# A change to a kernel

A Trainium2 kernel in raw Bass. Each change is traced through the code before it is run; then its result is given, and at the end why.

## The inputs

From the reference program:

~~~python
kernel_name = 'mk_conv_seq_d2_conv_nhwc512_r2_5fb94e'
~~~

The reference program's inputs, by name, type and shape:

~~~text
x: float32 [4, 32, 32, 256]
L0_conv_ln_g: float32 [256]
L0_conv_ln_b: float32 [256]
L0_conv_wq: float32 [256, 256]
L0_conv_bq: float32 [256]
L0_conv_wv: float32 [256, 256]
L0_conv_bv: float32 [256]
L0_conv_dw_w: float32 [256, 1, 7, 7]
L0_conv_dw_b: float32 [256]
L0_conv_pw_w: float32 [2, 256, 1, 1]
L0_conv_mq_w: float32 [256, 256]
L0_conv_mq_b: float32 [256]
L0_conv_mk_w: float32 [256, 256]
L0_conv_mk_b: float32 [256]
L0_conv_mv_w: float32 [256, 256]
L0_conv_mv_b: float32 [256]
L0_conv_mo_w: float32 [256, 256]
L0_conv_mo_b: float32 [256]
L0_conv_mlp_w: float32 [256, 256]
L0_conv_mlp_b: float32 [256]
L1_conv_w_theta: float32 [256, 32]
L1_conv_b_theta: float32 [32]
L1_conv_w_phi: float32 [256, 32]
L1_conv_b_phi: float32 [32]
L1_conv_w_g: float32 [256, 128]
L1_conv_b_g: float32 [128]
L1_conv_w_o: float32 [128, 256]
L1_conv_b_o: float32 [256]
L1_conv_sigma: float32 []
~~~

## The kernel

This version passes the check below. Parts that the changes do not touch are left out, as marked.

~~~python
from contextlib import ExitStack
import numpy as np
import concourse.bass as bass
from concourse import mybir
F32 = mybir.dt.float32
F32R = mybir.dt.float32r
I32 = mybir.dt.int32
ALU = mybir.AluOpType
ACT = mybir.ActivationFunctionType
AX = mybir.AxisListType
P = 128
B, H, W, C = 4, 32, 32, 256
HW = H * W
NT = HW // P
CB = C // P
R, KS = 2, 7
HG_, WG_ = H // R, W // R
S_ = HG_ * WG_
NH = 8
HD = C // NH
HQ = P // HD
NHG = NH // HQ
NJ = HW // C
C8, C2 = C // 8, C // 2
EPS = 1e-5
PADW = W + 2 * (KS // 2)
PLANE = 20
CROWS = HG_ + 2
UNITS = NHG * NJ
# ... lines 30 to 36 stand in the diff
K_XP = K_REF + 2 * S_
K_YP = K_XP + 1
K_M32 = K_YP + NT
K_N = K_M32 + 32
def shape_constants():
# ... lines 42 to 47 left out
    k[:, K_REF + S_:K_REF + 2 * S_] = np.tile(ref_y, WG_)[None]
# ... lines 49 to 53 left out
class Signal:
    def __init__(self, sem, per, unit=1, credit=False):
        self.sem, self.per, self.unit = sem, per, unit
        self.start = per * unit if credit else 0
    def at(self, b, n):
        return b * (self.per * self.unit) + (self.start + n * self.unit)
# ... lines 60 to 62 left out
class Bank:
    def __init__(self, filled, drained, uses):
        self.filled, self.drained = filled, drained
        self.uses = {key: n for n, key in enumerate(uses)}
        assert len(self.uses) == len(uses)
    def full(self, b, key):
        return b * len(self.uses) + (self.uses[key] + 2)
    def empty(self, b, key):
        return b * len(self.uses) + (self.uses[key] + 1)
    def done(self, b, key):
        return b * len(self.uses) + (self.uses[key] + 2)
class Use:
    def __init__(self, tile, filled, drained, before):
        self.tile, self.filled, self.drained = tile, filled, drained
        self.empty = before + 1
        self.full = before + 2
        self.done = before + 2
class Ring:
    def __init__(self, tiles, filled, drained, prologue, body, epilogue):
        self.tiles, self.filled, self.drained = tiles, filled, drained
# ... lines 83 to 88 left out
    def use(self, key, b):
# ... lines 90 to 95 left out
        first, order = self.orders[name]
        at = first + order.index(key)
        k = at % n
        before = at // n if name == "prologue" else turn * self.per_turn + at // n
        return Use(self.tiles[k], self.filled[k], self.drained[k], before)
    def settled(self, key, b):
        n = len(self.tiles)
        u = self.use(key, b)
        k = [i for i in range(n) if self.tiles[i] is u.tile][0]
        if key in self.orders["prologue"][1]:
            before = 0 if isinstance(b, int) and b == 0 else (b - 1) * self.per_turn + self.ahead[k]
        else:
            before = b * self.per_turn + self.ahead[k]
        return Use(u.tile, u.filled, u.drained, before - 1)
def build(nc, a, out):
# ... lines 111 to 113 left out
    with ctx:
        def sb(name, shape, dt=F32):
            return ctx.enter_context(nc.sbuf_tensor(name, shape, dt))
        def sem(name):
            return ctx.enter_context(nc.semaphore(name))
# ... lines 119 to 121 left out
        wq = sb("wq", [P, CB, C])
# ... lines 123 to 131 left out
        bq_all = sb("bq_all", [P, 2, C])
# ... lines 133 to 148 left out
        xa = sb("xa", [P, NT, C])
        xln = sb("xln", [P, NT, C])
        hat = xln
        qpad = sb("qpad", [P, CB, 2, PLANE, PADW])
# ... lines 153 to 156 left out
        samp = sb("samp", [P, CB, C])
# ... lines 158 to 162 left out
        mv1 = sb("mv1", [P, NT, 2])
        rs1 = sb("rs1", [P, 4, NT])
        k_st = sb("k_st", [P, NH, S_], F32R)
        q_st = sb("q_st", [P, NH, HW], F32R)
        vh = sb("vh", [P, 2, C])
        mx = sb("mx", [P, 2, HQ])
        mx_hl = sb("mx_hl", [P, 2, 2, HQ], F32R)
# ... lines 170 to 175 stand in the diff
        zn = sb("zn", [P, 2, NJ, C])
        mid = zn
        st2 = sb("st2", [P, NT, 6])
        mv2 = sb("mv2", [P, NT, 2])
        rs2 = sb("rs2", [P, 2, 4, NJ])
        zt = sb("zt", [P, CB, HW])
# ... lines 182 to 198 left out
        ps_s = ctx.enter_context(nc.psum_tensor("ps_s", [P, 4, S_], F32))
        ps_t = ctx.enter_context(nc.psum_tensor("ps_t", [P, 4, S_], F32))
        ps_v = ctx.enter_context(nc.psum_tensor("ps_v", [P, 2, S_], F32))
        ps_d = [ctx.enter_context(nc.psum_tensor(f"ps_d{k}", [P, 2, S_], F32)) for k in range(3)]
        two = range(2)
        qimg = [[("qimg", cb, jp) for jp in two] for cb in range(CB)]
        qh = [[("qh", hg, jp) for jp in two] for hg in range(NHG)]
        conv = [("conv", cb) for cb in range(CB)]
        front_order = qimg[0] + qimg[1] + conv + [("off",)] + qh[0] + qh[1] + [("samp",), ("kh",), ("vh",)]
        def in_turn(front):
            def side(keys):
                return keys if front else []
            order = []
            for s in range(UNITS + 3):
                if 1 <= s <= UNITS:
                    order.append(("mxt", s - 1))
                order += side({QIMG_AT[0]: qimg[0], QIMG_AT[1]: qimg[1],
                               CONV_AT[0]: conv[0:1], CONV_AT[1]: conv[1:2]}.get(s, []))
            for cb in two:
                order += [("z", cb, jp) for jp in two]
                if cb == 0:
                    order += side([("off",)])
                order += side(qh[cb])
            for cb in two:
                order += [("znt", cb, k) for k in range(CB)]
                order += [("mlp", cb, jp) for jp in two]
            order += side([("samp",)])
            order += [("yt", cb, k) for cb in two for k in range(CB)]
# ... lines 227 to 233 left out
        ring = Ring(ps_d, [sem(f"dense{k}_filled") for k in range(3)], [sem(f"dense{k}_drained") for k in range(3)],
                    front_order, in_turn(True), in_turn(False))
        use = ring.use
        s_bank = Bank(sem("scores_filled"), sem("scores_drained"),
# ... lines 238 to 240 left out
        v_bank = Bank(sem("values_filled"), sem("values_drained"), list(range(UNITS)))
        signals = []
        def signal(name, per, unit=1, credit=False):
            s = Signal(sem(name), per, unit, credit)
            signals.append(s)
            return s
# ... lines 247 to 249 left out
        setup_pool = sem("setup_fills")
        minus_rows = sem("minus_rows")
        xa_in = signal("xa_in", 1, 16)
        xb_in = signal("xb_in", 1, 16)
# ... lines 254 to 260 stand in the diff
        conv_in = [signal(f"conv_in{cb}", 4, 16) for cb in range(CB)]
        tanh_done = signal("tanh_done", 1)
        pos_step = signal("pos_step", 3)
        hat_dist = signal("hat_dist", 1 + NT)
        hat_relu = signal("hat_relu", 2)
        hat_done = signal("hat_done", 1)
        k_hi_done = signal("k_hi_done", 1)
        k_in = signal("k_in", 3 * NHG, 16, credit=True)
        q_hi_done = signal("q_hi_done", NHG * 2)
        q_in = [signal(f"q_in{hg}", 3, 16, credit=True) for hg in range(NHG)]
# ... lines 271 to 276 stand in the diff
        rsqrt2 = signal("rsqrt2", 2 * RSQRT_STEPS, credit=True)
        zn_done = signal("zn_done", NT)
        gelu_done = signal("mlp_gelu", 4)
        y_done = signal("y_done", 2, credit=True)
        ybo_done = signal("ybo_done", 2)
        th_hi = signal("th_hi", 2)
        ph_step = signal("ph_step", 3)
# ... lines 284 to 343 left out
        def gate(eng, name):
            eng.sem_inc(gates[name], 1)
# ... lines 346 to 349 left out
        def _(sp):
# ... lines 351 to 363 left out
            def load_a(b):
# ... lines 365 to 369 left out
                sp.dma_start(xa[:], x_rows[b].rearrange("(t p) c -> p t c", p=P)).then_inc(xa_in.sem, 16)
            def load_b(b):
                k = ring.settled(("z", 1, 1), b)
                sp.wait_ge(k.drained, k.done)
                gate(sp, "sp")
                k = ring.settled(("z", 0, 1), b)
                sp.wait_ge(k.drained, k.done)
                gate(sp, "sp")
                sp.dma_start(xb[:], x_rows[b].rearrange("(k p j) c -> p k j c", k=2, j=NJ)).then_inc(xb_in.sem, 16)
            def stack_conv(b, cb):
                for jp in range(2):
                    k = use(("qimg", cb, jp), b)
                    sp.wait_ge(k.drained, k.done)
                    gate(sp, "sp")
                if cb:
                    k = use(("conv", 0), b)
                    sp.wait_ge(k.filled, k.full)
                    gate(sp, "sp")
                for g in range(4):
                    r0 = g // 2 + g % 2
                    sp.dma_start(cstack[32 * g:32 * g + 32].rearrange("c k r x -> c k (r x)"),
                                 qpad[:, cb, 1 - g % 2, r0:r0 + CROWS, :].rearrange("c r x -> c (r x)")
                                 ).then_inc(conv_in[cb].sem, 16)
            def stack_q(b, hg):
                k = use(("qh", hg, 1), b)
                sp.wait_ge(k.drained, k.done)
# ... lines 396 to 399 left out
            def stack_k(b):
                k = use(("kh",), b)
                sp.wait_ge(k.drained, k.done)
# ... lines 403 to 407 left out
            def max_row(b, u):
                hg, j = divmod(u, NJ)
                k = use(("mxt", u), b)
                sp.wait_ge(k.drained, k.done)
                gate(sp, "sp")
                sp.dma_start(q_st[96:98, hg * HQ:(hg + 1) * HQ, j * S_:(j + 1) * S_].bitcast(F32),
                             mx_t[:, u % 2, :].bitcast(F32)).then_inc(max_in[u % 2].sem, 16)
            def turn(b, nb):
                if nb is not None:
                    load_a(nb)
                load_b(b)
                for s in range(UNITS + 3):
                    if 1 <= s <= UNITS:
                        max_row(b, s - 1)
                    if nb is not None and s in QIMG_AT:
                        if s == QIMG_AT[0]:
                            stack_conv(nb, 0)
                    if nb is not None and s == CONV_AT[0]:
                        stack_conv(nb, 1)
                if nb is not None:
                    stack_q(nb, 0)
                    stack_q(nb, 1)
                    stack_k(nb)
                for lh in range(2):
                    k = use(("mxt1", lh), b)
                    sp.wait_ge(k.drained, k.done)
                    gate(sp, "sp")
                    sp.dma_start(th_st[96:98, lh * 512:(lh + 1) * 512].bitcast(F32),
                                 mx_t[:, lh, 0:P].bitcast(F32)).then_inc(max1_in[lh].sem, 16)
                for cb in range(2):
                    for jp in range(2):
                        k = use(("o", cb, jp), b)
                        sp.wait_ge(k.drained, k.done)
# ... lines 441 to 453 left out
        def _(pe):
# ... lines 455 to 487 left out
            def open_bank(key, b):
                k = use(key, b)
                pe.wait_ge(k.drained, k.empty)
                return k.tile
            def close_bank(key, b, ins):
                ins.then_inc(use(key, b).filled, 1)
            def read_by(key, b):
                k = use(key, b)
                pe.wait_ge(k.drained, k.done)
            def q_image(b, cb):
                for jp in range(2):
                    ps = open_bank(("qimg", cb, jp), b)
                    if cb == 0:
                        pe.wait_ge(xln_ready.sem, xln_ready.at(b, jp + 1))
                    for jj in range(2):
                        for kt in range(2):
                            t = 4 * jp + 2 * jj + kt
                            ins = pe.matmul(ps[:, jj, :], xln[:, t, cb * P:(cb + 1) * P], wq[:, kt, :],
                                            start=kt == 0, stop=kt == 1)
                    close_bank(("qimg", cb, jp), b, ins)
            def conv_part(b, cb, hi):
                if hi == 0:
                    open_bank(("conv", cb), b)
                    pe.wait_ge(conv_in[cb].sem, conv_in[cb].at(b, 4))
                ps = use(("conv", cb), b).tile
                for dx in range(KS):
                    for k in range(4):
# ... lines 515 to 544 left out
            def keys(b):
                ps = open_bank(("kh",), b)
                read_by(("samp",), b)
                for hg in range(NHG):
                    for st in range(2):
                        ins = pe.matmul(ps[:, hg, :], w_kh[:, st, hg * P:(hg + 1) * P], samp[:, st, :],
                                        start=st == 0, stop=st == 1)
                close_bank(("kh",), b, ins)
            def value_rows(b):
                ps = open_bank(("vh",), b)
                for rb in range(2):
                    for st in range(2):
# ... lines 557 to 574 stand in the diff
                for cb in range(2):
                    ins = pe.transpose(ps[0:2 * HQ, 0, cb * P:(cb + 1) * P],
                                       mx_hl[:, cb].rearrange("p a h -> p (a h)").bitcast(F32), ident)
                close_bank(("mxt", u), b, ins)
            def shifted(b, u, pr):
                hg, j = divmod(u, NJ)
                if pr == 0:
                    pe.wait_ge(max_in[u % 2].sem, max_in[u % 2].at(b, u // 2 + 1))
                pe.wait_ge(t_bank.drained, t_bank.empty(b, (u, pr)))
                for hh in range(2):
                    h = 2 * pr + hh
                    for mt in range(2):
                        ins = pe.matmul(ps_t[:, 2 * hh + mt, :], k_st[0:98, hg * HQ + h, mt * P:(mt + 1) * P],
                                        q_st[0:98, hg * HQ + h, j * S_:(j + 1) * S_], start=True, stop=True)
                ins.then_inc(t_bank.filled, 1)
            def values(b, u):
                hg = u // NJ
                pe.wait_ge(t_bank.drained, t_bank.done(b, (u, 1)))
                pe.wait_ge(v_bank.drained, v_bank.empty(b, u))
# ... lines 594 to 602 left out
                ins.then_inc(v_bank.filled, 1)
            def project(b, cb):
                for jp in range(2):
                    ps = open_bank(("z", cb, jp), b)
                    pe.wait_ge(v_bank.drained, v_bank.done(b, UNITS - 1))
# ... lines 608 to 659 left out
            def scores1(b):
# ... lines 661 to 663 left out
                for lh in range(2):
                    pe.wait_ge(s_bank.drained, s_bank.empty(b, ("l1", lh)))
# ... lines 666 to 668 left out
                    ins.then_inc(s_bank.filled, 1)
            def attend1(b):
# ... lines 671 to 675 left out
                for lh in range(2):
                    pe.wait_ge(max1_in[lh].sem, max1_in[lh].at(b, 1))
                    pe.wait_ge(t_bank.drained, t_bank.empty(b, ("l1", lh)))
# ... lines 679 to 682 left out
                    ins.then_inc(t_bank.filled, 1)
                for lh in range(2):
                    ps = open_bank(("ag", lh), b)
                    pe.wait_ge(t_bank.drained, t_bank.done(b, ("l1", lh)))
# ... lines 687 to 700 left out
                for cb in range(2):
                    for jp in range(2):
# ... lines 703 to 705 left out
                        for jj in range(2):
                            j = 2 * jp + jj
                            ins = pe.matmul(ps[:, jj, :], ag[:, cb * 512 + j:cb * 512 + j + 4 * P - 3:4], w_o[:],
                                            start=True, stop=True)
                        close_bank(("o", cb, jp), b, ins)
            def turn(b, nb):
# ... lines 712 to 724 stand in the diff
                        q_image(nb, QIMG_AT.index(s))
                    for cb in range(CB):
                        if front and s in (CONV_AT[cb], CONV_AT[cb] + 1):
                            conv_part(nb, cb, s - CONV_AT[cb])
                for cb in range(2):
                    project(b, cb)
                    if front:
                        if cb == 0:
                            offsets(nb)
# ... lines 734 to 742 left out
                if front:
                    keys(nb)
                project1(b, "g", w_g, C2)
                turn_g(b)
                scores1(b)
                if front:
                    value_rows(nb)
                attend1(b)
            for cb in range(CB):
                q_image(0, cb)
            for cb in range(CB):
                conv_part(0, cb, 0)
                conv_part(0, cb, 1)
            offsets(0)
            queries(0, 0)
            queries(0, 1)
            sample(0)
# ... lines 760 to 764 left out
        def await_bank(eng, key, b):
            k = use(key, b)
            eng.wait_ge(k.filled, k.full)
            return k.tile
        def drain(ins, key, b):
            ins.then_inc(use(key, b).drained, 1)
        @block.scalar
# ... lines 772 to 777 stand in the diff
            def offset_tanh(b):
                ps = await_bank(act, ("off",), b)
                drain(act.activation(pos[:].rearrange("p a s -> p (a s)"), ps[:].rearrange("p a s -> p (a s)"),
                                     ACT.Tanh), ("off",), b)
            def query_hi(b, hg):
# ... lines 783 to 787 left out
                for jp in range(2):
                    ps = await_bank(act, ("qh", hg, jp), b)
                    act.activation(q_hi[:, jp * 512:(jp + 1) * 512], ps[:].rearrange("p a s -> p (a s)"),
                                   ACT.Identity, bias=bqh_c[:, hg:hg + 1]).then_inc(q_hi_done.sem, 1)
            def hats(b):
                act.wait_ge(pos_step.sem, pos_step.at(b, 3))
                act.activation(hat_x[:], pos[:, 1, :], ACT.Abs, bias=consts[:, K_XP:K_XP + 1]).then_inc(hat_dist.sem, 1)
                k = use(("qh", 1, 1), b)
                act.wait_ge(k.filled, k.full)
                for t in range(NT):
                    act.activation(hat[:, t, :], pos[:, 0, :], ACT.Abs,
                                   bias=consts[:, K_YP + t:K_YP + t + 1]).then_inc(hat_dist.sem, 1)
                act.wait_ge(hat_dist.sem, hat_dist.at(b, 1))
                act.activation(hat_x[:], hat_x[:], ACT.Relu, bias=1.0, scale=-1.0).then_inc(hat_relu.sem, 1)
                act.wait_ge(hat_dist.sem, hat_dist.at(b, 1 + NT))
                act.activation(hat[:], hat[:], ACT.Relu, bias=1.0, scale=-1.0).then_inc(hat_relu.sem, 1)
            def sampled(b):
                ps = await_bank(act, ("samp",), b)
                drain(act.activation(samp[:], ps[:], ACT.Copy), ("samp",), b)
            def key_hi(b):
                act.wait_ge(q_in[1].sem, q_in[1].at(b, 3))
                ps = await_bank(act, ("kh",), b)
# ... lines 810 to 812 left out
            def max_out(b, u):
                ps = await_bank(act, ("mxt", u), b)
                if u >= 2:
                    act.wait_ge(max_in[u % 2].sem, max_in[u % 2].at(b, u // 2))
                else:
                    act.wait_ge(max_in[u % 2].sem, max_in[u % 2].before(b, UNITS // 2))
                    act.wait_ge(max1_in[u % 2].sem, max1_in[u % 2].before(b, 1))
                drain(act.activation(mx_t[:, u % 2, :], ps[0:2 * HQ, 0, :], ACT.Copy), ("mxt", u), b)
            def exps(b, u):
                for pr in range(2):
                    act.wait_ge(t_bank.filled, t_bank.full(b, (u, pr)))
                    if u < 2 and pr == 0:
                        for key in (("o", 1, 1), ("o", 1, 0), ("den",)):
                            k = ring.settled(key, b)
                            act.wait_ge(k.filled, k.full)
                    if u >= 2 and pr == 0:
                        act.wait_ge(v_bank.filled, v_bank.full(b, u - 2))
                    act.activation(prob[:, u % 2, 2 * pr:2 * pr + 2].rearrange("p h m s -> p (h m) s"), ps_t[:],
                                   ACT.Exp).then_inc(t_bank.drained, 1)
            def norm_turned(b, cb):
                for kt in range(CB):
                    ps = await_bank(act, ("znt", cb, kt), b)
                    drain(act.activation(zt[:, kt, cb * 512:(cb + 1) * 512], ps[:].rearrange("p a s -> p (a s)"),
                                         ACT.Identity, bias=lnb_c[:, kt:kt + 1], scale=lng_c[:, kt:kt + 1]),
                          ("znt", cb, kt), b)
            def mlp_gelu(b, cb):
                for jp in range(2):
                    k = use(("mlp", cb, jp), b)
                    act.wait_ge(k.drained, k.done)
                    act.activation(mid[:, cb, 2 * jp:2 * jp + 2, :], mid[:, cb, 2 * jp:2 * jp + 2, :],
                                   ACT.Gelu).then_inc(gelu_done.sem, 1)
            def output_turned(b):
                for cb in range(2):
                    for kt in range(CB):
                        ps = await_bank(act, ("yt", cb, kt), b)
                        drain(act.activation(
                            zt[:, kt, cb * 512:(cb + 1) * 512].rearrange("p (q j) -> p j q", j=NJ),
                            ps[:].rearrange("p a (c q) -> p (a c) q", c=2), ACT.Copy), ("yt", cb, kt), b)
            def theta_hi(b):
                for lh in range(2):
                    ps = await_bank(act, ("th", lh), b)
                    act.activation(th_st[0:96, lh * 512:(lh + 1) * 512], ps[0:96].rearrange("p a s -> p (a s)"),
                                   ACT.Identity, bias=bth_c[0:96]).then_inc(th_hi.sem, 1)
            def attend1(b):
                ps = await_bank(act, ("gt",), b)
                drain(act.activation(g_m[:], ps[:, 0, :].rearrange("p (m d) -> p m d", m=2), ACT.Copy), ("gt",), b)
                for lh in range(2):
                    ps = await_bank(act, ("mxt1", lh), b)
                    act.wait_ge(max_in[lh].sem, max_in[lh].at(b, UNITS // 2))
                    drain(act.activation(mx_t[:, lh, 0:P], ps[0:8, 0, 0:P], ACT.Copy), ("mxt1", lh), b)
                for lh in range(2):
                    act.wait_ge(t_bank.filled, t_bank.full(b, ("l1", lh)))
                    act.wait_ge(v_bank.filled, v_bank.full(b, UNITS - 1))
# ... lines 866 to 868 left out
                for lh in range(2):
                    ps = await_bank(act, ("ag", lh), b)
                    drain(act.activation(ag[:, lh * 512:(lh + 1) * 512], ps[:].rearrange("p a s -> p (a s)"),
                                         ACT.Copy), ("ag", lh), b)
            def turn(b, nb):
                front = nb is not None
                for s in range(UNITS + 3):
                    if 1 <= s <= UNITS:
# ... lines 877 to 882 stand in the diff
                    offset_tanh(nb)
                    query_hi(nb, 0)
                    query_hi(nb, 1)
# ... lines 886 to 891 left out
                if front:
                    sampled(nb)
                output_turned(b)
                theta_hi(b)
# ... lines 896 to 901 stand in the diff
            query_hi(0, 0)
            query_hi(0, 1)
            hats(0)
# ... lines 905 to 910 left out
        def _(dve):
            dve.memset(k_st[96:98, :, :].bitcast(F32), -1.0).then_inc(minus_rows, 1)
            dve.memset(ph_st[96:98, :].bitcast(F32), -1.0).then_inc(minus_rows, 1)
            dve.wait_ge(consts_in, N_CONST_IN)
            dve.tensor_copy(vec_rows[:, 1, :].rearrange("r (d h) -> r d h", h=HQ),
                            vec_rows[:, 0, :].rearrange("r (h d) -> r d h", h=HQ)).then_inc(setup_dve, 1)
            dve.tensor_copy(vec_rows[:, 2, :].rearrange("r (k c) -> r k c", k=4),
                            vec_rows[:, 0, :].rearrange("r (c k) -> r k c", k=4)).then_inc(setup_dve, 1)
            for w, wp in ((t_mq, t_mqp), (t_mk, t_mkp)):
                dve.tensor_copy(wp.rearrange("p t (g d h) -> p (t g) d h", g=NHG, h=HQ),
                                w.rearrange("p t (g h d) -> p (t g) d h", g=NHG, h=HQ)).then_inc(setup_dve, 1)
# ... lines 922 to 927 left out
            dve.tensor_tensor(bqh_c, ps_v[:, 0, 0:2], mqb_c, ALU.add).then_inc(setup_dve, 1)
            dve.tensor_tensor(bkh_c, ps_v[:, 0, 2:4], mkb_c, ALU.add).then_inc(setup_dve, 1)
            dve.wait_ge(setup_pe, 8)
            dve.tensor_tensor(bvh_all[:], ps_t[:, 2, :], mvb_all[:], ALU.add).then_inc(setup_dve, 1)
# ... lines 932 to 945 left out
            def row_stats(b):
                dve.wait_ge(xa_in.sem, xa_in.at(b, 1))
                dve.wait_ge(xln_ready.sem, xln_ready.before(b, 2))
                for t in range(NT):
                    dve.bn_stats(st1[:, t, :], xa[:, t, :]).then_inc(ln1_stat.sem, 1)
            def row_deviation(b):
                dve.wait_ge(ln1_stat.sem, ln1_stat.at(b, NT))
                gate(dve, "dve")
                for t in range(NT):
# ... lines 955 to 960 stand in the diff
                dve.tensor_tensor(part, part, over_rows(lng_all, NJ), ALU.mult).then_inc(ln1_scaled.sem, 1)
                dve.wait_ge(ln1_scaled.sem, ln1_scaled.at(b, half + 1))
                dve.tensor_tensor(part, part, over_rows(lnb_all, NJ), ALU.add).then_inc(xln_ready.sem, 1)
            def q_image(b, cb):
                for jp in range(2):
                    if jp == 0:
                        for c in range(CB):
                            k = ring.settled(("conv", c), b)
                            dve.wait_ge(k.filled, k.full)
                    ps = await_bank(dve, ("qimg", cb, jp), b)
                    drain(dve.tensor_tensor(
                        qpad[:, cb, :, 8 * jp + 2:8 * jp + 10, KS // 2:KS // 2 + W],
                        ps[:].rearrange("p a (r q x) -> p q (a r) x", q=2, x=W),
                        bq_all[:].rearrange("p a (r q x) -> p q (a r) x", q=2, x=W), ALU.add), ("qimg", cb, jp), b)
            def query_lo(b, hg):
                for jp in range(2):
                    ps = await_bank(dve, ("qh", hg, jp), b)
                    n = slice(jp * 512, (jp + 1) * 512)
                    dve.wait_ge(q_hi_done.sem, q_hi_done.at(b, 2 * hg + jp + 1))
                    drain(dve.scalar_tensor_tensor(q_lo[:, n], ps[:].rearrange("p a s -> p (a s)"),
                                                   bqh_c[:, hg:hg + 1], q_hi[:, n].bitcast(F32), ALU.add,
                                                   ALU.subtract), ("qh", hg, jp), b)
            def positions(b):
                k = use(("off",), b)
                flat = pos[:].rearrange("p a s -> p (a s)")
                dve.wait_ge(k.drained, k.done)
                dve.tensor_tensor(flat, flat, refs, ALU.add).then_inc(pos_step.sem, 1)
                dve.wait_ge(pos_step.sem, pos_step.at(b, 1))
                dve.tensor_scalar(flat, flat, 1.0, float(H // R) / 2.0, ALU.add, ALU.mult).then_inc(pos_step.sem, 1)
                dve.wait_ge(pos_step.sem, pos_step.at(b, 2))
                dve.tensor_scalar(flat, flat, 1.0, 0.5 * (W - 1), ALU.add, ALU.mult).then_inc(pos_step.sem, 1)
            def hats(b):
                dve.wait_ge(hat_relu.sem, hat_relu.at(b, 2))
                dve.tensor_tensor(hat[:], hat[:], hat_x[:].rearrange("p (a s) -> p a s", a=1).broadcast_to([P, NT, S_]),
                                  ALU.mult).then_inc(hat_done.sem, 1)
            def key_lo(b):
                ps = await_bank(dve, ("kh",), b)
                dve.wait_ge(k_hi_done.sem, k_hi_done.at(b, 1))
                for hg in range(NHG):
                    ins = dve.scalar_tensor_tensor(k_lo[:, hg, :], ps[:, hg, :], bkh_c[:, hg:hg + 1],
                                                   k_hi[:, hg, :].bitcast(F32), ALU.add, ALU.subtract)
                drain(ins, ("kh",), b)
# ... lines 1003 to 1016 stand in the diff
                    dve.wait_ge(k.filled, k.full)
                else:
                    for lh in range(2):
                        k = ring.settled(("mxt1", lh), b)
                        dve.wait_ge(k.filled, k.full)
                dve.tensor_copy(mx_hl[:, :, 0, :], mx[:]).then_inc(max_hi.sem, 1)
# ... lines 1023 to 1032 stand in the diff
            def residual(b, cb):
                for jp in range(2):
                    ps = await_bank(dve, ("z", cb, jp), b)
                    if cb == 0 and jp == 0:
# ... lines 1037 to 1040 left out
                    drain(ins, ("z", cb, jp), b)
                    k = use(("z", cb, jp), b)
                    dve.wait_ge(k.drained, k.done)
                    for jj in range(2):
                        n = cb * NJ + 2 * jp + jj
                        dve.bn_stats(st2[:, n, :], z[:, cb, 2 * jp + jj, :]).then_inc(ln2_stat.sem, 1)
# ... lines 1047 to 1054 left out
                for j in range(NJ):
                    n = cb * NJ + j
                    dve.tensor_scalar(zn[:, cb, j, :], z[:, cb, j, :], mv2[:, n, 0:1], rs2[:, cb, 1, j:j + 1],
                                      ALU.subtract, ALU.mult).then_inc(zn_done.sem, 1)
            def mlp_bias(b, cb):
                for jp in range(2):
                    ps = await_bank(dve, ("mlp", cb, jp), b)
                    drain(dve.tensor_tensor(mid[:, cb, 2 * jp:2 * jp + 2, :], ps[:], over_rows(mlpb_all, 2),
                                            ALU.add), ("mlp", cb, jp), b)
            def theta_lo(b):
                for lh in range(2):
                    ps = await_bank(dve, ("th", lh), b)
                    dve.wait_ge(th_hi.sem, th_hi.at(b, lh + 1))
                    rows = th_st[C8:2 * C8, lh * 512:(lh + 1) * 512]
                    drain(dve.scalar_tensor_tensor(rows, ps[C8:2 * C8].rearrange("p a s -> p (a s)"),
                                                   bth_c[C8:2 * C8], rows.bitcast(F32), ALU.add, ALU.subtract),
                          ("th", lh), b)
            def pooled(b, name, dst, m):
                for lh in range(2):
                    ps = await_bank(dve, (name, lh), b)
                    drain(dve.tensor_reduce(
# ... lines 1076 to 1078 left out
                for lh in range(2):
                    k = use((name, lh), b)
                    dve.wait_ge(k.drained, k.done)
            def phi(b):
                pooled(b, "ph", ph_pool, 3 * C8)
                dve.tensor_scalar(ph_pool[0:96], ph_pool[0:96], bph_c[0:96], None, ALU.add).then_inc(ph_step.sem, 1)
# ... lines 1085 to 1087 left out
                dve.tensor_tensor(ph_st[64:96], ph_pool[64:96], ph_st[64:96].bitcast(F32),
                                  ALU.subtract).then_inc(ph_step.sem, 1)
            def g_rows(b):
                pooled(b, "g", g_pool, C2)
                dve.tensor_scalar(g_pool[:], g_pool[:], bg_c, None, ALU.add).then_inc(g_bias.sem, 1)
            def maxima1(b):
                for lh in range(2):
                    dve.wait_ge(s_bank.filled, s_bank.full(b, ("l1", lh)))
                    k = use(("mxt", UNITS - 1), b)
                    dve.wait_ge(k.filled, k.full)
                    dve.wait_ge(max_split.sem, max_split.at(b, UNITS))
                    dve.tensor_reduce(mx[:, lh, :], ps_s[:], AX.X, ALU.max).then_inc(s_bank.drained, 1)
                    dve.wait_ge(s_bank.drained, s_bank.done(b, ("l1", lh)))
                    dve.tensor_copy(mx_hl[:, lh, 0, :], mx[:, lh, :]).then_inc(max1_hi.sem, 1)
                    dve.wait_ge(max1_hi.sem, max1_hi.at(b, lh + 1))
                    dve.tensor_tensor(mx_hl[:, lh, 1, :], mx[:, lh, :], mx_hl[:, lh, 0, :].bitcast(F32),
                                      ALU.subtract).then_inc(max1_split.sem, 1)
            def result(b):
                ps = await_bank(dve, ("den",), b)
                drain(dve.reciprocal(rd1[:], ps[:, 0, 0:NT]), ("den",), b)
                k = use(("den",), b)
                dve.wait_ge(k.drained, k.done)
                dve.tensor_scalar(rd1[:], rd1[:], sg_c, None, ALU.mult).then_inc(rd1_step.sem, 1)
                dve.wait_ge(rd1_step.sem, rd1_step.at(b, 1))
                for cb in range(2):
                    dve.wait_ge(ybo_done.sem, ybo_done.at(b, cb + 1))
                    for jp in range(2):
                        ps = await_bank(dve, ("o", cb, jp), b)
                        for jj in range(2):
                            j = 2 * jp + jj
                            n = cb * NJ + j
                            ins = dve.scalar_tensor_tensor(z[:, cb, j, :], ps[:, jj, :], rd1[:, n:n + 1],
                                                           z[:, cb, j, :], ALU.mult, ALU.add)
                        drain(ins, ("o", cb, jp), b)
            def turn(b, nb):
# ... lines 1123 to 1129 stand in the diff
                        if s == 0:
                            row_stats(nb)
                        if s == 1:
# ... lines 1133 to 1138 stand in the diff
                residual(b, 0)
                if front:
                    positions(nb)
                    query_lo(nb, 0)
                residual(b, 1)
                if front:
                    query_lo(nb, 1)
                mlp_bias(b, 0)
                if front:
# ... lines 1148 to 1155 left out
                if front:
                    value_rows(nb)
                result(b)
            row_stats(0)
            row_deviation(0)
            row_norm(0, 0)
            row_norm(0, 1)
            q_image(0, 0)
            q_image(0, 1)
            positions(0)
            query_lo(0, 0)
            query_lo(0, 1)
            hats(0)
            key_lo(0)
            value_rows(0)
            with dve.Fori(0, B - 1) as b:
# ... lines 1172 to 1174 left out
        def _(pool):
            pool.memset(dw_g[:], 0.0).then_inc(setup_pool, 1)
            pool.memset(vec_rows[:], 0.0).then_inc(setup_pool, 1)
            pool.memset(qpad[:], 0.0).then_inc(setup_pool, 1)
# ... lines 1179 to 1181 left out
            pool.tensor_copy(t_bv, bv_c.rearrange("p (t a) -> p t a", a=1).broadcast_to([P, 2, P])).then_inc(setup_pool, 1)
            pool.tensor_copy(pw_all[:].rearrange("p t o c -> p (t o) c"),
                             pw_c.rearrange("p (t a) -> p t a", a=1).broadcast_to([P, 4, P])).then_inc(setup_pool, 1)
            pool.tensor_tensor(
                conv_w[:].rearrange("p k h x c -> p (k h x) c"),
                dw_g[:].rearrange("p k h (x a) -> p (k h x) a", a=1).broadcast_to([P, 8 * 2 * KS, 32]),
                consts[:, K_M32:K_M32 + 32].rearrange("p (a c) -> p a c", a=1).broadcast_to([P, 8 * 2 * KS, 32]),
# ... lines 1189 to 1208 stand in the diff
                for cb in range(2):
                    for kt in range(CB):
                        k = use(("yt", cb, kt), b)
# ... lines 1212 to 1218 stand in the diff
_INS = ['x', 'L0_conv_ln_g', 'L0_conv_ln_b', 'L0_conv_wq', 'L0_conv_bq', 'L0_conv_wv', 'L0_conv_bv', 'L0_conv_dw_w',
        'L0_conv_dw_b', 'L0_conv_pw_w', 'L0_conv_mq_w', 'L0_conv_mq_b', 'L0_conv_mk_w', 'L0_conv_mk_b',
        'L0_conv_mv_w', 'L0_conv_mv_b', 'L0_conv_mo_w', 'L0_conv_mo_b', 'L0_conv_mlp_w', 'L0_conv_mlp_b',
        'L1_conv_w_theta', 'L1_conv_b_theta', 'L1_conv_w_phi', 'L1_conv_b_phi', 'L1_conv_w_g', 'L1_conv_b_g',
# ... lines 1223 to 1240 left out
~~~

## The check

Each version is built for the chip and then run in the instruction-level simulator with its race detector on. The run must end, and the outputs must be finite and agree with the reference within bounds. A version can fail by a data race, a semaphore race, a deadlock, NaN or inf, wrong values, a read of memory that it has not written, or a refusal by the build. The simulator fills memory that was never written with NaN and refuses most reads of bytes that still belong to an earlier tile.

## Change 1, to the kernel above

~~~diff
--- before.py
+++ after.py
@@ -30,7 +30,7 @@
 NEWTON = 3
 RSQRT_STEPS = 3 + 3 * NEWTON
 QIMG_AT = (3, 4)
-CONV_AT = (7, 9)
+CONV_AT = (6, 8)
 N_ROWS = 21
 K_ID = 0
 K_REF = K_ID + P
@@ -170,6 +170,8 @@
         mx_t = sb("mx_t", [2 * HQ, 2, 2 * P], F32R)
         prob = sb("prob", [P, 2, HQ, 2, S_])
         rden = sb("rden", [P, S_])
+        rden_one = sb("rden_one", [P, S_ // 32])
+        rden_cols = sb("rden_cols", [P, S_])
         att = sb("att", [P, NHG, HW])
         xb = sb("xb", [P, 2, NJ, C])
         z = sb("z", [P, 2, NJ, C])
@@ -254,7 +256,7 @@
         xb_biased = signal("xb_biased", 1, credit=True)
         ln1_stat = signal("ln1_stat", NT, credit=True)
         ln1_aggr = signal("ln1_aggr", NT)
-        rsqrt1 = signal("rsqrt1", RSQRT_STEPS, credit=True)
+        rsqrt1 = signal("rsqrt1", RSQRT_STEPS + 1, credit=True)
         ln1_norm = signal("ln1_norm", NT)
         ln1_scaled = signal("ln1_scaled", 2)
         xln_ready = signal("xln_ready", 2, credit=True)
@@ -271,6 +273,9 @@
         max_hi = signal("max_hi", UNITS)
         max_split = signal("max_split", UNITS)
         max_in = [signal(f"max_in{k}", UNITS // 2, 16, credit=True) for k in range(2)]
+        den_turned = signal("den_turned", UNITS)
+        den_inv = signal("den_inv", UNITS)
+        den_spread = signal("den_spread", UNITS)
         rden_done = signal("rden_done", UNITS)
         ln2_stat = signal("ln2_stat", NT, credit=True)
         ln2_aggr = signal("ln2_aggr", NT)
@@ -557,18 +562,17 @@
                         ins = pe.matmul(ps[:, rb, :], samp[:, st, rb * P:(rb + 1) * P], w_vh[:, st, :],
                                         start=st == 0, stop=st == 1)
                 close_bank(("vh",), b, ins)
-            def scores(b, u):
+            def scores(b, u, cb):
                 hg, j = divmod(u, NJ)
-                if u == 0:
+                if u == 0 and cb == 0:
                     pe.wait_ge(k_in.sem, k_in.at(b, 3 * NHG))
-                if j == 0:
+                if j == 0 and cb == 0:
                     pe.wait_ge(q_in[hg].sem, q_in[hg].at(b, 3))
-                for cb in range(2):
-                    pe.wait_ge(s_bank.drained, s_bank.empty(b, (u, cb)))
-                    for h in range(HQ):
-                        ins = pe.matmul(ps_s[:, h, :], q_st[0:96, hg * HQ + h, j * S_ + cb * P:j * S_ + (cb + 1) * P],
-                                        k_st[0:96, hg * HQ + h, :], start=True, stop=True)
-                    ins.then_inc(s_bank.filled, 1)
+                pe.wait_ge(s_bank.drained, s_bank.empty(b, (u, cb)))
+                for h in range(HQ):
+                    ins = pe.matmul(ps_s[:, h, :], q_st[0:96, hg * HQ + h, j * S_ + cb * P:j * S_ + (cb + 1) * P],
+                                    k_st[0:96, hg * HQ + h, :], start=True, stop=True)
+                ins.then_inc(s_bank.filled, 1)
             def max_rows(b, u):
                 ps = open_bank(("mxt", u), b)
                 pe.wait_ge(max_split.sem, max_split.at(b, u + 1))
@@ -712,13 +716,15 @@
                 front = nb is not None
                 for s in range(UNITS + 3):
                     if s < UNITS:
-                        scores(b, s)
+                        scores(b, s, 0)
+                    if 2 <= s <= UNITS + 1:
+                        shifted(b, s - 2, 0)
                     if 1 <= s <= UNITS:
                         max_rows(b, s - 1)
-                    if 2 <= s <= UNITS + 1:
-                        shifted(b, s - 2, 0)
                     if s >= 3:
                         values(b, s - 3)
+                    if s < UNITS:
+                        scores(b, s, 1)
                     if 2 <= s <= UNITS + 1:
                         shifted(b, s - 2, 1)
                     if front and s in QIMG_AT:
@@ -772,6 +778,13 @@
         def _(act):
             act.wait_ge(consts_in, N_CONST_IN)
             act.wait_ge(setup_dve, 13)
+            def row_norm(b):
+                act.wait_ge(rsqrt1.sem, rsqrt1.at(b, RSQRT_STEPS + 1))
+                k = ring.settled(("samp",), b)
+                act.wait_ge(k.drained, k.done)
+                for t in range(NT):
+                    act.activation(xln[:, t, :], xa[:, t, :], ACT.Identity, bias=rs1[:, 0, t:t + 1],
+                                   scale=rs1[:, 1, t:t + 1]).then_inc(ln1_norm.sem, 1)
             def conv_gelu(b, cb):
                 ps = await_bank(act, ("conv", cb), b)
                 drain(act.activation(gel[:, cb, :], ps[:, 0, :], ACT.Gelu, bias=dwb_c[:, cb:cb + 1]), ("conv", cb), b)
@@ -877,6 +890,8 @@
                         max_out(b, s - 1)
                     if 2 <= s <= UNITS + 1:
                         exps(b, s - 2)
+                    if front and s == 1:
+                        row_norm(nb)
                 if front:
                     conv_gelu(nb, 0)
                     conv_gelu(nb, 1)
@@ -896,6 +911,7 @@
                 if front:
                     key_hi(nb)
                 attend1(b)
+            row_norm(0)
             conv_gelu(0, 0)
             conv_gelu(0, 1)
             offset_tanh(0)
@@ -955,6 +971,8 @@
                     dve.bn_aggr(mv1[:, t, :], st1[:, t, :]).then_inc(ln1_aggr.sem, 1)
                 dve.wait_ge(ln1_aggr.sem, ln1_aggr.at(b, NT))
                 rsqrt(rsqrt1, b, 0, mv1[:, :, 1], rs1)
+                dve.scalar_tensor_tensor(rs1[:, 0], mv1[:, :, 0], -1.0, rs1[:, 1], ALU.mult,
+                                         ALU.mult).then_inc(rsqrt1.sem, 1)
             def row_norm(b, half):
                 part = xln[:, half * NJ:(half + 1) * NJ, :]
                 dve.wait_ge(ln1_norm.sem, ln1_norm.at(b, (half + 1) * NJ))
@@ -1003,14 +1021,14 @@
             def value_rows(b):
                 ps = await_bank(dve, ("vh",), b)
                 drain(dve.tensor_tensor(vh[:], ps[:], over_rows(bvh_all, 2), ALU.add), ("vh",), b)
-            def maxima(b, u):
-                if u:
+            def maxima(b, u, cb):
+                if cb == 0 and u:
                     dve.wait_ge(max_split.sem, max_split.at(b, u))
-                else:
+                elif cb == 0:
                     dve.wait_ge(max1_split.sem, max1_split.before(b, 2))
-                for cb in range(2):
-                    dve.wait_ge(s_bank.filled, s_bank.full(b, (u, cb)))
-                    dve.tensor_reduce(mx[:, cb, :], ps_s[:], AX.X, ALU.max).then_inc(s_bank.drained, 1)
+                dve.wait_ge(s_bank.filled, s_bank.full(b, (u, cb)))
+                dve.tensor_reduce(mx[:, cb, :], ps_s[:], AX.X, ALU.max).then_inc(s_bank.drained, 1)
+            def split_maxima(b, u):
                 dve.wait_ge(s_bank.drained, s_bank.done(b, (u, 1)))
                 if u:
                     k = use(("mxt", u - 1), b)
@@ -1023,10 +1041,15 @@
                 dve.wait_ge(max_hi.sem, max_hi.at(b, u + 1))
                 dve.tensor_tensor(mx_hl[:, :, 1, :], mx[:], mx_hl[:, :, 0, :].bitcast(F32),
                                   ALU.subtract).then_inc(max_split.sem, 1)
+            def denominators(b, u):
+                dve.wait_ge(v_bank.filled, v_bank.full(b, u))
+                dve.transpose(rden[:], ps_v[:, 1, :]).then_inc(den_turned.sem, 1)
+                dve.wait_ge(den_turned.sem, den_turned.at(b, u + 1))
+                dve.reciprocal(rden_one[:], rden[:, 0:S_:32]).then_inc(den_inv.sem, 1)
             def normalise(b, u):
                 hg, j = divmod(u, NJ)
-                dve.wait_ge(v_bank.filled, v_bank.full(b, u))
-                dve.reciprocal(rden[:], ps_v[:, 1, :]).then_inc(rden_done.sem, 1)
+                dve.wait_ge(den_spread.sem, den_spread.at(b, u + 1))
+                dve.transpose(rden[:], rden_cols[:]).then_inc(rden_done.sem, 1)
                 dve.wait_ge(rden_done.sem, rden_done.at(b, u + 1))
                 dve.tensor_tensor(att[:, hg, j * S_:(j + 1) * S_], ps_v[:, 0, :], rden[:],
                                   ALU.mult).then_inc(v_bank.drained, 1)
@@ -1123,7 +1146,12 @@
                 front = nb is not None
                 for s in range(UNITS + 3):
                     if s < UNITS:
-                        maxima(b, s)
+                        maxima(b, s, 0)
+                    if s >= 3:
+                        denominators(b, s - 3)
+                    if s < UNITS:
+                        maxima(b, s, 1)
+                        split_maxima(b, s)
                     if s >= 3:
                         normalise(b, s - 3)
                     if front:
@@ -1133,6 +1161,7 @@
                             row_deviation(nb)
                         if s == 2:
                             row_norm(nb, 0)
+                        if s == 3:
                             row_norm(nb, 1)
                         if s in QIMG_AT:
                             q_image(nb, QIMG_AT.index(s))
@@ -1189,20 +1218,17 @@
                 ALU.mult).then_inc(setup_pool, 1)
             pool.tensor_scalar(bo_all[:], bo_all[:], sg_c, None, ALU.mult).then_inc(setup_pool, 1)
             pool.wait_ge(setup_pool, 8)
-            def row_norm(b):
-                pool.wait_ge(rsqrt1.sem, rsqrt1.at(b, RSQRT_STEPS))
-                k = ring.settled(("samp",), b)
-                pool.wait_ge(k.drained, k.done)
-                gate(pool, "pool")
-                for t in range(NT):
-                    pool.tensor_scalar(xln[:, t, :], xa[:, t, :], mv1[:, t, 0:1], rs1[:, 1, t:t + 1], ALU.subtract,
-                                       ALU.mult).then_inc(ln1_norm.sem, 1)
+            def spread(b, u):
+                pool.wait_ge(den_inv.sem, den_inv.at(b, u + 1))
+                pool.tensor_copy(rden_cols[:].rearrange("p (k r) -> p k r", r=32),
+                                 rden_one[:].rearrange("p (k r) -> p k r", r=1).broadcast_to([P, S_ // 32, 32])
+                                 ).then_inc(den_spread.sem, 1)
             def turn(b, nb):
-                if nb is not None:
-                    row_norm(nb)
                 pool.wait_ge(xb_in.sem, xb_in.at(b, 1))
                 flat = xb[:].rearrange("p k j c -> p (k j) c")
                 pool.tensor_tensor(flat, flat, over_rows(mob_all, NT), ALU.add).then_inc(xb_biased.sem, 1)
+                for u in range(UNITS):
+                    spread(b, u)
                 for cb in range(2):
                     pool.wait_ge(gelu_done.sem, gelu_done.at(b, 2 * cb + 2))
                     pool.tensor_tensor(z[:, cb], z[:, cb], mid[:, cb], ALU.add).then_inc(y_done.sem, 1)
@@ -1212,7 +1238,6 @@
                         pool.wait_ge(k.filled, k.full)
                         gate(pool, "pool")
                     pool.tensor_tensor(z[:, cb], z[:, cb], over_rows(bo_all, NJ), ALU.add).then_inc(ybo_done.sem, 1)
-            row_norm(0)
             with pool.Fori(0, B - 1) as b:
                 turn(b, b + 1)
             turn(B - 1, None)
~~~

### Trace

1. The hunks in order.
- `CONV_AT` goes from (7, 9) to (6, 8): the ring order built by `in_turn`, PE turn and SP turn.
- New SBUF `rden_one` [128, 8] and `rden_cols` [128, 256], about 1 KiB per partition.
- `rsqrt1` counts `RSQRT_STEPS + 1`.
- New semaphores `den_turned`, `den_inv`, `den_spread`, each UNITS per turn.
- PE `scores` takes `cb`, and the PE turn reorders scores, shifted, max_rows and values.
- ACT gains `row_norm`, called at s == 1 and in the prologue.
- DVE writes `rs1[:, 0]` after `rsqrt`.
- DVE `maxima` is split; `denominators` is new; `normalise` transposes back into `rden`.
- DVE turn reordered, with `row_norm(nb, 1)` moved to s == 3.
- Pool loses `row_norm` and gains `spread`.

2. Constants for the loops: NHG = 256/128 = 2, NJ = 1024/256 = 4, UNITS = 8, so s runs 0 to 10. The ring has three banks, `ps_d0` to `ps_d2`, and `k = at % n` with n = 3. A use opens its bank with `pe.wait_ge(k.drained, k.empty)`, where `empty = before + 1`: every earlier use of that bank must be drained.

3. `CONV_AT`: does the new position change which bank the convolutions get? The body order with (6, 8), by s:
- s1: mxt0 (0); s2: mxt1 (1)
- s3: mxt2 (2), qimg0 (3, 4)
- s4: mxt3 (5), qimg1 (6, 7)
- s5: mxt4 (8)
- s6: mxt5 (9), conv0 (10)
- s7: mxt6 (11)
- s8: mxt7 (12), conv1 (13)

The constant `first` shifts all indices equally. conv0 at 10 and conv1 at 13 lie three apart, so they share one bank. With (7, 9) the order was mxt6, conv0, mxt7, conv1: distance two, different banks.

4. Sharing a bank is harmless only if conv0 is drained before PE must open conv1. PE runs `conv_part(nb, cb, s - CONV_AT[cb])` at s = CONV_AT[cb] and the step after it. So conv0 opens at s = 6 and has its second part at s = 7, and conv1 opens at s = 8 through `open_bank(("conv", cb), b)`. That wait needs the `drained` increment for conv0, since conv0 is the immediately preceding use of that bank.

5. Who drains conv0? ACT, in `conv_gelu`: `drain(act.activation(gel[:, cb, :], ps[:, 0, :], ACT.Gelu, ...), ("conv", cb), b)`. In the ACT turn the `if front:` with `conv_gelu(nb, 0)` stands at the indentation of `for s in range(UNITS + 3)`, after that loop. ACT must therefore first finish all its steps, including s = 9, which calls `exps(b, 7)`.

6. Can ACT finish s = 9 while PE stands at s = 8? `exps(b, 7)` waits `t_bank.full(b, (7, 0))`. That increment comes from `shifted(b, s - 2, 0)` with s - 2 = 7, which PE issues at s = 9. PE's queue has not reached it: at s = 8 PE issued `shifted(6, 0)`, `max_rows(7)`, `values(5)`, `shifted(6, 1)`, then blocks in `conv_part(nb, 1, 0)`. The Trainium skill states that matmuls start and complete in program order; only weight loads are pulled ahead. ACT is strict FIFO, so `conv_gelu` cannot overtake `exps(7)`. The cycle is PE (open conv1) to ACT (drain conv0) to ACT `exps(7)` to PE s = 9.

7. Could another engine supply the missing drain? The ring's drains are tied to keys, and the count for this bank lacks exactly conv0's. The DVE drains qimg keys, ACT drains mxt and conv. DVE at s = 9 itself waits in `denominators(b, 6)` for `values(6)` of PE's s = 9. Nothing else increments it. The prologue uses its own order `qimg[0] + qimg[1] + conv + ...`, with conv0 and conv1 adjacent, so it is not stuck; the block arises in the first turn with a front, b = 0.

8. Remaining places: PE order of scores. At step s, `scores(s, 0)` needs `maxima(s-1, 1)`, DVE's step s-1. `denominators(s-3)` needs `values(s-3)`, placed before `scores(s, 1)`. `values(s-3)` needs `normalise(s-4)`, DVE step s-1. No circle among these at s = 3, 5 or 7.

9. Reciprocal path: `v_bank` is held until `normalise` increments `v_bank.drained`. `dve.transpose` of 32x32 blocks from `ps_v[:, 1, :]` into `rden` is followed by a wait on `den_turned`; columns 0, 32, ..., 224 give [128, 8] into `rden_one`. Pool reads only SBUF and waits on `den_inv`, so the no-PSUM rule holds. `rden_cols` is written once per unit and read after `den_spread`. The next write of `rden_cols` follows `den_inv` for u + 1, which the DVE reaches after waiting `rden_done` for u. That ordering closes it.

10. LN1: the new `scalar_tensor_tensor` reads `rs1[:, 1]` after `rsqrt(...)`. Whether `rsqrt` ends with a wait on its last step lies in omitted lines, so this stays open. The Vector page of the Trainium skill warns that a same-engine read after write is not safe without a wait. The algebra is right: x * r + (-mean * r). ACT waits for count `RSQRT_STEPS + 1`, and `ln1_norm` still receives NT increments.

11. Weighing: the open point in step 10 could only be a possible race. The cycle of steps 3 to 6 is certain on every schedule, because it rests on the printed ring order, three banks and in-order queues. The forecast is a deadlock in the first turn, with PE waiting at s = 8 to open the bank for conv1.

Verdict before the run: it deadlocks (chance of passing: 3 in 100).

### Result

The version deadlocked.

~~~text
DeadlockException: Deadlock detected!
simulate(): machine quiescent with 10 timeline(s) still parked — deadlock:
  Core 0: PE waits for ACT, ACT waits for PE.
  The program has branches, so an instruction said to be still to come may never run.
  Core 0: PE is stuck at I-1073 (EventSemaphore, just before kernel.py:520): dense0_drained (Sem103) is 9 and must be >= 10. ACT I-2079 (Activation, kernel.py:833) adds 1 on each pass of its loop, and ACT is stuck in that loop at I-2183; 30 more instructions would add to it.
  Core 0: ACT is stuck at I-2183 (RegisterAlu, just before kernel.py:843): shifted_filled (Sem108) is 15 and must be >= 16. PE I-667 (Matmult, kernel.py:591) adds 1 on each pass of its loop, and PE is stuck in that loop at I-1073; 35 more instructions would add to it.
  Core 0: DVE is stuck at I-2847 (StreamTranspose, kernel.py:1046): values_filled (Sem110) is 7 and must be >= 8. PE I-729 (Matmult, kernel.py:605) adds 1 on each pass of its loop, and PE is stuck in that loop at I-1073; 15 more instructions would add to it.
  Core 0: PL is stuck at I-3508 (TensorCopy, kernel.py:1223): den_inv (Se
~~~

## Trying a fix

Steps 3 to 6 found this. `dense0_drained` at 9, wanting 10, is PE opening conv1 behind undrained conv0; ACT's `shifted_filled` 15 of 16 is `exps(b, 7)`. DVE's `values_filled` 7 of 8 is `denominators(b, 6)` behind the same PE stall. PL's part is cut. The convolutions need different banks.

~~~diff
--- before.py
+++ after.py
@@ -31,5 +31,5 @@
 RSQRT_STEPS = 3 + 3 * NEWTON
 QIMG_AT = (3, 4)
-CONV_AT = (6, 8)
+CONV_AT = (7, 9)
 N_ROWS = 21
 K_ID = 0
~~~

The order becomes mxt6 (10), conv0 (11), mxt7 (12), conv1 (13). conv1 then reuses the bank of mxt6, which ACT drains at s = 7, and conv0's bank is next wanted by z at 14, after the loop. Conv0 at s = 6 would block index 13 whichever key stood there, so (6, 7) fails too. The reciprocal path, the scores order and ACT's `row_norm` stay. A race in later turns, or over the left-out `load_a` and `rsqrt` lines, could still show. Chance of passing: 85 in 100.

The patched version passed the check.

The run confirms that `CONV_AT = (7, 9)` removes the deadlock with the rest of change 1 kept; the patched version was not run on a chip. It cures the fault and gives up the convolutions' one-step-earlier start. The race that the forecast feared in left-out lines did not show. Another place to mend is ACT's turn, by draining conv0 with `conv_gelu` inside the loop before PE opens conv1; that was not tried. Two sentences before the run were too wide: the convolutions need not have different banks, and conv0 at s = 6 does not block index 13 in every case. It does with (6, 7), where index 13 is mxt7 at s = 8. With (6, 9), index 13 is conv1, which PE opens at s = 9 after both `shifted(b, 7, 0)` and `shifted(b, 7, 1)`; ACT can then leave its loop and drain conv0, so this cycle does not form although the bank is shared. That was not run.

## Why change 1 failed

The rule is in the code: `k = at % n`, and `open_bank` waits until every earlier use of that bank is drained. Before the change, the spacing of two gave conv1 another bank, and PE opened it at s = 9, after it had issued `shifted(b, 7, 0)`. A chip would hang too (not run): the waits are semaphore waits and, by the Trainium skill, ACT's queue is strict FIFO and PE's matmuls keep program order.

The trace in hindsight. Steps 3 to 6 decided it and hold; step 7 also placed DVE rightly. Step 10 left open whether `rsqrt` waits before `rs1[:, 1]` is read, because those lines are left out. The patched version keeps the added `scalar_tensor_tensor`, and its run reported no race there, though the print does not show which wait orders it. Step 3 relied on the body's starting index, in a left-out line, only as a constant shift, which is sound.

To carry over. When a step constant shifts uses in a round-robin ring of banks, recount each use's index modulo the bank count, then check that the drain of the earlier use on that bank does not come after work that needs the waiting engine's later steps.
